# A change to a kernel

A Trainium2 kernel in raw Bass. Each change is traced through the code before it is run; then its result is given, and at the end why.

## The inputs

From the reference program:

~~~python
kernel_name = 'mk_adj_preln_d4_adj_256_09f4ef'
~~~

The reference program's inputs, by name, type and shape:

~~~text
x: float32 [2708, 256]
adj: float32 [2708, 2708]
L0_gnn_Wm: float32 [256, 256]
L0_gnn_al: float32 [64]
L0_gnn_ar: float32 [64]
L1_gnn_gat_W: float32 [3, 256, 256]
L1_gnn_gat_a: float32 [3, 512, 1]
L1_gnn_edge_Wih: float32 [768, 256]
L1_gnn_edge_Whh: float32 [768, 256]
L1_gnn_edge_bih: float32 [768]
L1_gnn_edge_bhh: float32 [768]
L1_gnn_node_Wih: float32 [768, 256]
L1_gnn_node_Whh: float32 [768, 256]
L1_gnn_node_bih: float32 [768]
L1_gnn_node_bhh: float32 [768]
L2_gnn_W: float32 [256, 512]
L3_gnn_W: float32 [256, 256]
L3_gnn_B: float32 [256]
~~~

## The kernel

This version passes the check below. Parts that the changes do not touch are left out, as marked.

~~~python
from contextlib import ExitStack
import numpy as np
import concourse.bass as bass
from concourse import mybir
F32 = mybir.dt.float32
F16 = mybir.dt.float16
BF16 = mybir.dt.bfloat16
FP8 = mybir.dt.float8e4
ALU = mybir.AluOpType
ACT = mybir.ActivationFunctionType
AX = mybir.AxisListType
RMAX = bass.bass_isa.ReduceOp.max
P = 128
def gnn_stack_kernel(nc, t_in, out):
    N, D = t_in["x"].shape[0], 256
    NREAL = out.shape[0]
    NT = N // P
    DC = D // P
    H0, F0 = 4, 64
    C0 = F0 + 1
    H1 = 3
    EPS = 1e-5
    TINY = 1e-30
    NEAR_ZERO = 1e-12
    SLOPE = 0.2
    G0 = [(0, 8), (8, 7), (15, 7)]
# ... lines 27 to 31 left out
    ROUND = 1.5 * 2.0 ** 23
    NORM1 = [(0, 15), (15, NT)]
    NORM2 = [(0, 11), (11, 18), (18, NT)]
    NORM_LAG = 3
    HW_EARLY = 17
    NRING = 5
    NMASK = 29
    MASKED = -240.0
    QUARTER = NT * P // 2
    assert N == NT * P and DC == 2
    with ExitStack() as ctx:
        def sb(name, shape, dt=F32):
            return ctx.enter_context(nc.sbuf_tensor(name, shape, dt))
        sems = {}
        def sem(name):
            if name not in sems:
                sems[name] = ctx.enter_context(nc.semaphore(name))
            return sems[name]
        AT = sb("AT", [P, NT, N], FP8)
        X = sb("X", [P, NT, D])
# ... lines 52 to 55 left out
        junk = scratch[:].bitcast(BF16)
# ... lines 57 to 59 left out
        sens_count = sb("sens_count", [P, len(G0) * NT])
        sens_any = sb("sens_any", [P, 1], mybir.dt.int32)
        AR = 30298
        arena = sb("arena", [P, AR])
        PS = ctx.enter_context(nc.psum_tensor("PS", [P, 8, 512], F32))
        class Arena:
            def __init__(self):
                self.at = 0
# ... lines 68 to 85 left out
        MOV = a0.take(NT, H0, 2, 2 * C0, dt=F16, size=2)
        mask_at = a0.at
        MASK = a0.take(NMASK, 1024, dt=FP8, size=1)
        a0m = Arena()
        a0m.at = mask_at
        HTF = a0m.take(NT, H0 * C0)
        assert a0m.at <= a0.at
        ELB = a0.take(2, 1024)
        STG = a0.take(4, 1024)
        e_at = a0.at
        E = a0.take(8, 4 * C0)
        DA = a0.take(8, 4 * C0)
        a0w = Arena()
        a0w.at = e_at
        WM = a0w.take(DC, D)
        WMT = a0w.take(DC, D)
        TS = a0w.take(3, 4 * 2 * C0)
        HS = a0w.take(2, D)
        HTS = a0w.take(2, D)
        assert a0w.at <= a0.at
        ALR = a0.take(DC, 2 * H0)
        WAL = a0.take(DC, 2 * H0)
        ELR = a0.take(NT, 2 * H0)
        ELC = a0.take(NT * H0)
        NER = a0.take(NT, H0)
        COEF = a0.take(4, NT * H0)
        MX = a0.take(NT * H0)
        ELT = a0.take(P)
        RD = a0.take(8, H0)
        a1 = Arena()
        H32 = a1.take(NT, D)
        HHL = a1.take(NT, 2, D + 2, dt=F16, size=2)
        EB = a1.take(H1, N)
        ab = Arena()
        ab.at = a1.at - H1 * N
        GWT = ab.take(H1 * DC, D)
        AROW = a1.take(2, QUARTER)
        HT1 = AROW[:, 0, 0:4 * P].rearrange("p (s c) -> p s c", s=2)
        WIH = a1.take(DC, 3 * D)
        WHH = a1.take(DC, 3 * D)
        GW = a1.take(H1 * DC, D)
        gru_at = a1.at
        SH = a1.take(4 * P)
        NSS = a1.take(D)
        au = Arena()
        au.at = a1.at - D
        UP = au.take(NT, 3 * H1 + 1, dt=F16, size=2)
        HWS = a1.take(H1, 2, D + 2, dt=F16, size=2)
        TRZ = a1.take(2 * D)
        GT = a1.take(D)
        GN = a1.take(D)
        GD = TRZ[:, 0:D]
        BIAS = a1.take(4 * D, dt=BF16, size=2)
        tmp = Arena()
        tmp.at = gru_at + 4 * P + D
        BR = tmp.take(4 * D)
        BRB = tmp.take(2 * D)
        assert tmp.at <= a1.at - 2 * D
        BP = scratch[:, 0:2 * D].bitcast(BF16)
        a2 = Arena()
        HW = a2.take(2, NT, 2 * (D + 2), dt=F16, size=2)
        MB = a2.take(2, N)
        a2t_at = a2.at
        T = a2.take(NRING, 1024, dt=BF16, size=2)
        PW = a2.take(NRING, 1024, dt=BF16, size=2)
# ... lines 151 to 159 left out
        ES = a2.take(NT, D)
# ... lines 161 to 176 left out
        NEI = a3.take(D)
# ... lines 178 to 181 left out
        MSG = a4.take(NT, D)
# ... lines 183 to 186 left out
        DIST = a4.take(4, 1024)
        RCP = a4.take(2, 1024)
        WT = a4.take(3, 1024)
        DN = sb("DN", [P, NT])
        NOTI = sb("NOTI", [P, P])
        E1 = sb("E1", [P, NT, H1])
        E2 = sb("E2", [P, NT * H1])
        FR = ln[:, 0:H1, :].rearrange("p a b -> p (a b)")
# ... lines 195 to 197 left out
        ET = sb("ET", [P, P])
        ones3 = sb("ones3", [4, P], BF16)
        EP_D = nc.dram_tensor("e_rows", [NT, H1, P], F32, kind="Internal").ap()
        MN_D = nc.dram_tensor("m_rows", [NT, H1, P], F32, kind="Internal").ap()
        H_D = nc.dram_tensor("h_saved", [P, NT, D], F32, kind="Internal").ap()
        HW_D = nc.dram_tensor("hw_saved", [H1, P, NT, 2 * (D + 2)], F16, kind="Internal").ap()
        EL_D = nc.dram_tensor("el_rows", [NT, H0, P], F32, kind="Internal").ap()
        block = ctx.enter_context(nc.Block())
        adjT = t_in["adjT"].rearrange("(j p) i -> j p i", p=P)
        units0 = [(g, h) for g in range(len(G0)) for h in range(H0)]
        chunk0 = [(g, j) for g in range(len(G0)) for j in range(NT)]
        banks_before = {}
        cnt = 0
        for g, (b0, nb) in enumerate(G0):
# ... lines 212 to 216 left out
        def parts_before(q):
            return sum(len(norm_parts[i]) for i in range(q))
        def norm2_blocks(t):
            blocks = []
            for t0, t1 in NORM2[:-1]:
                per_step = 3 if t1 < NT - 6 else 4
                first = t0 + per_step * (t - t1 - NORM_LAG)
                blocks += list(range(max(first, t0), min(first + per_step, t1))) if t >= t1 + NORM_LAG else []
            return blocks
        def row_items(t):
            done = [min(2 * NT, max(0, 2 * NT * s // (NT - 1))) for s in (t - 1, t)]
            return [divmod(i, 2) for i in range(*done)]
        units1 = [(h, g) for h in range(H1) for g in range(len(G0))]
        def layer3_needed(eng):
            eng.wait_ge(sem("flag"), 1)
            return eng.value_load(sens_any[0:1, 0:1], min_val=0, max_val=1)
        def link_on(eng, name):
            s = sem(name)
            state = [0]
            def link(ins):
                state[0] += 1
                ins.then_inc(s, 1)
                eng.wait_ge(s, state[0])
            return link
        @block.sync
        def _(sp):
# ... lines 243 to 246 left out
            def load_chunk(n):
                g, j = chunk0[n]
                b0, nb = G0[g]
                if n >= 4:
                    sp.wait_ge(sem("stg_used"), n - 3)
                    sp.wait_ge(sem("checked"), n - 3)
                sp.dma_start(STG[:, n % 4, 0:nb * P], adjT[j, :, b0 * P:(b0 + nb) * P]
                             ).then_inc(sem(f"stg{n % 4}"), 16)
            def load_el(n):
                g, h = units0[n]
                b0, nb = G0[g]
                if n >= 2:
                    sp.wait_ge(sem("masks_built"), (n - 1) * NT)
                sp.dma_start(ELB[:, n % 2, 0:nb * P].rearrange("p (k q) -> p k q", q=P),
                             EL_D[b0:b0 + nb, h, :].partition_broadcast(P)).then_inc(sem(f"elb{n % 2}"), 16)
# ... lines 262 to 265 left out
            sp.wait_ge(sem("el_rows"), 16)
            load_el(0)
            load_el(1)
            for q in range(4):
                for n in range(NT + 11 * q, NT + 11 * (q + 1)):
                    load_chunk(n)
                load_el(2 + q)
            for n in range(6, len(units0)):
                load_el(n)
            sp.dma_start(A1[:], t_in["gat_a"]).then_inc(sem("w1"), 16)
            sp.dma_start(DN[:], t_in["diag"]).then_inc(sem("dn"), 16)
            sp.wait_ge(sem("bank_full"), banks_before[(len(G0) - 1, H0)] + G0[-1][1])
            sp.dma_start(GWT.rearrange("p (h c) d -> p h c d", h=H1),
                         t_in["gatWT"].rearrange("h (c p) k -> p h c k", p=P)).then_inc(sem("w1"), 16)
            def load_bias(raw, rawb, ih, hh, name):
                sp.dma_start(raw[0:3, 0:3 * D], t_in[ih].partition_broadcast(3)).then_inc(sem(name), 16)
                sp.dma_start(raw[0:3, 3 * D:4 * D], t_in[hh][2 * D:3 * D].partition_broadcast(3)).then_inc(sem(name), 16)
                sp.dma_start(rawb[0:3, :], t_in[hh][0:2 * D].partition_broadcast(3)).then_inc(sem(name), 16)
# ... lines 284 to 298 left out
            def save_products(t):
                sp.wait_ge(sem("hw_lo"), H1 * (t + 1))
                sp.dma_start(HW_D[:, :, t, :].rearrange("h p c -> p h c"),
                             HWS.rearrange("p h a c -> p h (a c)")).then_inc(sem("hw_dma"), 16)
            def load_rows(t, c):
                if t >= 1:
                    sp.wait_ge(sem("rmax"), H1 * (2 * t + c - 1))
                sp.dma_start(AROW[:, c, :], t_in["adj"][t * P:(t + 1) * P, c * QUARTER:(c + 1) * QUARTER]
                             ).then_inc(sem(f"arow{c}"), 16)
            def load_products(h, t0, t1):
                sp.dma_start(HW[:, h % 2, t0:t1, :], HW_D[h, :, t0:t1, :]).then_inc(sem(f"hwb{h % 2}"), 16)
            def load_maxima(h):
                sp.dma_start(MB[:, h % 2, :].rearrange("p (t q) -> p t q", q=P),
                             MN_D[:, h, :].partition_broadcast(P)).then_inc(sem(f"mb{h % 2}"), 16)
# ... lines 313 to 332 left out
            sp.wait_ge(sem("bank_full1"), NT)
            load_products(2, 0, NT)
            load_maxima(2)
            sp.wait_ge(sem("bank_full1"), 2 * NT)
# ... lines 337 to 341 left out
            def write_out(done, before):
                for g, (b0, nb) in enumerate(G0):
                    sp.wait_ge(sem(done), before + b0 + nb)
                    last = b0 + nb == NT
                    full = nb - 1 if last else nb
                    sp.dma_start(out[b0 * P:(b0 + full) * P, :].rearrange("(t p) d -> p t d", p=P),
                                 X[:, b0:b0 + full, :]).then_inc(sem("out"), 16)
                    if last:
                        sp.dma_start(out[(NT - 1) * P:NREAL, :], X[0:NREAL - (NT - 1) * P, NT - 1, :]
                                     ).then_inc(sem("out"), 16)
                sp.wait_ge(sem("out"), 16 * (len(G0) + 1))
            with sp.If(layer3_needed(sp) == 1):
# ... lines 354 to 356 left out
                for m, (g, j) in enumerate(chunk0):
# ... lines 358 to 360 left out
                    sp.dma_start(DIST[:, m % 4, 0:nb * P], adjT[j, :, b0 * P:(b0 + nb) * P]
                                 ).then_inc(sem(f"stg{m % 4}"), 16)
                write_out("x_l3", 0)
            with sp.Else():
                write_out("x_l2", 0)
        @block.gpsimd
        def _(pool):
# ... lines 368 to 379 left out
            for t in range(NT):
                if t >= 3:
                    pool.wait_ge(sem("mov"), t - 2)
                pool.wait_ge(sem("htf"), t + 1)
                pool.tensor_tensor(TS[:, t % 3, :].rearrange("p (h b c) -> p h b c", h=H0, b=2)[:, :, 1, :],
                                   HTF[:, t, :].rearrange("p (h c) -> p h c", c=C0),
                                   COEF[:, 3, t * H0:(t + 1) * H0].unsqueeze(2).to_broadcast([P, H0, C0]),
                                   ALU.mult).then_inc(sem("t_d"), 1)
            for n, (g, h) in enumerate(units0):
                b0, nb = G0[g]
                if n == H0 + 2:
                    pool.wait_ge(sem("sens_max"), 1)
                    pool.partition_all_reduce(small[:, 21:22], small[:, 20:21], P, RMAX).then_inc(sem("sens_gmax"), 1)
                Ev = E[:, 0:nb, :]
                Dv = DA[:, 0:nb, h * C0:(h + 1) * C0]
                co = [COEF[:, q, :].rearrange("p (t h) -> p t h", h=H0)[:, b0:b0 + nb, h:h + 1].to_broadcast([P, nb, C0])
                      for q in range(2)]
# ... lines 397 to 406 left out
                if h == heads - 1:
# ... lines 408 to 413 left out
                    pool.sem_inc(sem("da_used"), 1)
            pool.wait_ge(sem("bank_full"), banks_before[(len(G0) - 1, H0)] + G0[-1][1])
            pool.memset(HHL[:, :, 0, D:D + 2], 1.0).then_inc(sem("hhl_pad"), 1)
            for t in range(NT):
# ... lines 418 to 421 left out
            def gru_tail(count, t, h_blk, trz, n, d):
                pool.wait_ge(sem("n"), count)
                link(pool.tensor_tensor(d, h_blk, n, ALU.subtract))
                link(pool.tensor_scalar(trz[:, D:2 * D], trz[:, D:2 * D], 0.5, 0.5, ALU.mult, ALU.add))
                link(pool.tensor_tensor(d, trz[:, D:2 * D], d, ALU.mult))
                link(pool.tensor_tensor(d, d, n, ALU.add))
                link(pool.tensor_scalar(d, d, DN[:, t:t + 1], 1.0, ALU.mult, ALU.mult))
                pool.tensor_tensor(X[:, t, :], X[:, t, :], d, ALU.add).then_inc(sem("gru_x"), 1)
# ... lines 430 to 439 left out
            pool.wait_ge(sem("bank_full1"), H1 * NT)
# ... lines 441 to 455 left out
        def _(act):
# ... lines 457 to 463 left out
            def norm_sqrt(q, part=0):
                t0, t1 = norm_parts[q][part]
                count = parts_before(q) + part + 1
                act.wait_ge(sem("var"), count)
                act.activation(ln[:, 1, t0:t1], ln[:, 0, t0:t1], ACT.Sqrt).then_inc(sem("sqrt"), 1)
            def norm_ready(q, part=0):
                act.wait_ge(sem("rstd"), parts_before(q) + part + 1)
            def norm_block(q, t, full, high=None):
                act.activation(full[:, t, :], X[:, t, :], ACT.Relu, bias=ln[:, 5, t:t + 1],
                               scale=ln[:, 2, t:t + 1]).then_inc(sem(f"h{q}"), 1)
                if high is not None:
                    act.activation(high[:, t, 0, 0:D], X[:, t, :], ACT.Relu, bias=ln[:, 5, t:t + 1],
                                   scale=ln[:, 2, t:t + 1]).then_inc(sem(f"hi{q}"), 1)
            norm_sqrt(0)
            norm_ready(0)
            def norm(t):
                if t >= 2:
                    act.wait_ge(sem("h_tr"), t - 1)
                act.activation(HS[:, t % 2, :], X[:, t, :], ACT.Relu, bias=ln[:, 5, t:t + 1],
                               scale=ln[:, 2, t:t + 1]).then_inc(sem("h"), 1)
            def ht_out(t):
                act.wait_ge(sem("ht_mm"), t + 1)
                act.activation(HTF[:, t, :].rearrange("p (h c) -> p h c", c=C0)[:, :, 0:F0],
                               PS[:, 2 + t % 2, 0:D].rearrange("p (h c) -> p h c", c=F0), ACT.Copy
                               ).then_inc(sem("htf"), 1)
            norm(0)
            for t in range(NT):
# ... lines 491 to 493 left out
                if t >= 2:
                    act.wait_ge(sem("ht_mm"), t - 1)
                act.activation(HTS[:, t % 2, :], PS[:, t % 2, 0:D], ACT.Copy).then_inc(sem("hT"), 1)
                if t >= 1:
                    ht_out(t - 1)
# ... lines 499 to 505 left out
                act.activation(MOV[:, t, :, 0, :], TS[:, t % 3, :].rearrange("p (h c) -> p h c", h=H0), ACT.Copy
                               ).then_inc(sem("mov_hi"), 1)
            pos = 0
            casts = list(range(NT, 3 * NT))
            for g, (b0, nb) in enumerate(G0):
                for u in range(H0 + 1):
                    if g == 0 and u < 4:
                        for n in casts[11 * u:11 * (u + 1)]:
                            gg, j = chunk0[n]
                            bb, nn = G0[gg]
                            act.wait_ge(sem(f"stg{n % 4}"), 16 * (n // 4 + 1))
                            act.activation(AT[:, j, bb * P:(bb + nn) * P], STG[:, n % 4, 0:nn * P], ACT.Copy, saturate=False
                                           ).then_inc(sem("stg_used"), 1)
                    if u == 0:
                        if g >= 1:
                            act.wait_ge(sem("da_used"), g)
# ... lines 522 to 525 left out
                    if g == 0 and u == 0:
                        act.wait_ge(sem("mov"), NT)
                    for k in range(nb):
                        act.wait_ge(sem("bank_full"), banks_before[(g, u)] + k + 1)
                        act.activation((DA if u == 0 else E)[:, k, :], PS[:, k, 0:4 * C0], ACT.Copy
                                       ).then_inc(sem("bank_free"), 1)
            def turn_mask(g, j):
                blk = AT[:, j, G0[g][0] * P:(G0[g][0] + G0[g][1]) * P]
                act.activation(blk, blk, ACT.Copy, scale=-MASKED, bias=MASKED, saturate=False).then_inc(sem("ab"), 1)
            norm_ready(1, 0)
            for t in range(NT + 1):
# ... lines 537 to 589 left out
                            act.wait_ge(sem("p_used"), m - NRING + 1)
                        act.activation(PW[:, m % NRING, 0:nb * P], T[:, m % NRING, 0:nb * P], ACT.Exp, scale=LN2
                                       ).then_inc(sem("p_exp"), 1)
# ... lines 593 to 649 left out
        def _(dve):
            link = link_on(dve, "dve_chain")
            def norm_stats(q, t):
                dve.bn_stats(stats[:, t, :], X[:, t, :]).then_inc(sem("st"), 1)
                dve.wait_ge(sem("st"), q * NT + t + 1)
                dve.bn_aggr(mv[:, t, :], stats[:, t, :]).then_inc(sem("ag"), 1)
            def norm_scales(q, part=0):
# ... lines 657 to 668 left out
                dve.scalar_tensor_tensor(out=row[5], in0=mv[:, t0:t1, 0], scalar=-1.0, in1=row[2],
                                         op0=ALU.mult, op1=ALU.mult).then_inc(sem("rstd"), 1)
            for t in range(NT):
                if t == 0:
                    dve.wait_ge(sem("x_in"), 32)
                norm_stats(0, t)
            norm_scales(0)
            def count_sensitive(n):
                nb = G0[chunk0[n][0]][1]
                if n >= 1:
                    dve.wait_ge(sem("checked"), n)
                dve.scalar_tensor_tensor(out=junk[:, 0:nb * P], in0=STG[:, n % 4, 0:nb * P], scalar=1.0,
                                         in1=STG[:, n % 4, 0:nb * P], op0=ALU.is_lt, op1=ALU.logical_and,
                                         accum_out=sens_count[:, n:n + 1]).then_inc(sem("checked"), 1)
            dve.wait_ge(sem("rstd"), 1)
            for t in range(8):
                nb = G0[0][1]
                dve.wait_ge(sem(f"stg{t % 4}"), 16 * (t // 4 + 1))
                dve.tensor_copy(AT[:, t, 0:nb * P], STG[:, t % 4, 0:nb * P], saturate=False).then_inc(sem("stg_used"), 1)
                count_sensitive(t)
            dve.wait_ge(sem("wal_mm"), 1)
            dve.tensor_copy(WAL, PS[:, 4, 0:2 * DC * H0].rearrange("p (c n) -> p c n", c=DC)).then_inc(sem("wal"), 1)
            for t in range(8, NT):
                nb = G0[0][1]
                dve.wait_ge(sem(f"stg{t % 4}"), 16 * (t // 4 + 1))
                dve.tensor_copy(AT[:, t, 0:nb * P], STG[:, t % 4, 0:nb * P], saturate=False).then_inc(sem("stg_used"), 1)
                count_sensitive(t)
            dve.wait_ge(sem("ht_mm"), NT)
# ... lines 697 to 703 left out
            CO = [COEF[:, q, :].rearrange("p (t h) -> p t h", h=H0) for q in range(4)]
# ... lines 705 to 714 left out
            def low_part(t):
                dve.wait_ge(sem("mov_hi"), t + 1)
                dve.tensor_tensor(MOV[:, t, :, 1, :], TS[:, t % 3, :].rearrange("p (h c) -> p h c", h=H0),
                                  MOV[:, t, :, 0, :], ALU.subtract).then_inc(sem("mov"), 1)
            for t in range(NT):
                if t >= 3:
                    dve.wait_ge(sem("mov"), t - 2)
                dve.wait_ge(sem("htf"), t + 1)
                dve.tensor_tensor(TS[:, t % 3, :].rearrange("p (h b c) -> p h b c", h=H0, b=2)[:, :, 0, :],
# ... lines 724 to 728 left out
            low_part(NT - 1)
            dve.wait_ge(sem("mov"), NT)
            dve.wait_ge(sem("t_d"), NT)
            def reciprocals(g, heads):
                dve.wait_ge(sem("e_used"), g * H0 + heads)
                RDg = RD[:, 0:G0[g][1], 0:heads]
                link(dve.tensor_scalar(RDg, DA[:, 0:G0[g][1], :].rearrange("p k (h c) -> p k h c", c=C0)
                                       [:, :, 0:heads, F0], TINY, None, ALU.max))
                dve.reciprocal(RDg, RDg).then_inc(sem("rden0"), 1)
            for n, (g, h) in enumerate(units0):
                b0, nb = G0[g]
                dve.wait_ge(sem(f"elb{n % 2}"), 16 * (n // 2 + 1))
                for j in range(NT):
                    m = n * NT + j
                    if g >= 1 and h == 0:
                        dve.wait_ge(sem("stg_used"), g * NT + j + 1)
                    if g == 0 and h == 0 and j == 0:
                        dve.wait_ge(sem("stg_used"), NT)
                    if m >= NMASK:
                        n_old, j_old = divmod(m - NMASK, NT)
                        g_old, h_old = units0[n_old]
                        if j_old < NT - 1:
                            dve.wait_ge(sem("mask_used"), n_old * (NT - 1) + j_old + 1)
                        else:
                            dve.wait_ge(sem("bank_full"), banks_before[(g_old, h_old + 1)] + G0[g_old][1])
                    dve.scalar_tensor_tensor(out=MASK[:, m % NMASK, 0:nb * P], in0=ELB[:, n % 2, 0:nb * P],
                                             scalar=NER[:, j, h:h + 1], in1=AT[:, j, b0 * P:(b0 + nb) * P],
                                             op0=ALU.is_gt, op1=ALU.mult, saturate=False).then_inc(sem("masks_built"), 1)
                    if n == len(units0) - 1 and 3 <= j < 3 + NORM1[0][1]:
                        if j == 3:
                            dve.wait_ge(sem("da_used"), len(G0) - 1)
                        norm_stats(1, j - 3)
                    if g == 0 and j % 2 == 1:
                        nn = NT + h * NT // 2 + j // 2
                        dve.wait_ge(sem(f"stg{nn % 4}"), 16 * (nn // 4 + 1))
                        count_sensitive(nn)
                if n == H0:
                    dve.wait_ge(sem("checked"), len(chunk0))
                    dve.tensor_reduce(small[:, 20:21], sens_count[:], AX.X, ALU.max).then_inc(sem("sens_max"), 1)
                if n == H0 + 3:
                    dve.wait_ge(sem("sens_gmax"), 1)
                    dve.tensor_scalar(sens_any[:], small[:, 21:22], 0.0, None, ALU.is_gt).then_inc(sem("flag"), 1)
                if h == 0 and g >= 1:
                    reciprocals(g - 1, H0)
            norm_scales(1, 0)
            reciprocals(len(G0) - 1, H0 - 1)
            dve.wait_ge(sem("bank_full"), banks_before[(len(G0) - 1, 1)])
            for t in range(NT):
                blk = AT[:, t, t * P:(t + 1) * P]
                dve.tensor_tensor(blk, blk, NOTI[:], ALU.mult, saturate=False).then_inc(sem("diag0"), 1)
            g, h = units0[-1]
            b0, nb = G0[g]
# ... lines 781 to 793 left out
            link(dve.tensor_tensor(Xh, Xh, Dv[:, :, 0:F0], ALU.add))
            dve.wait_ge(sem("da_used"), len(G0))
            dve.sem_inc(sem("x_l0"), 1)
            dve.wait_ge(sem("u_mm"), 1)
# ... lines 798 to 806 left out
            def bias_sum(br, brb, loaded, count):
                dve.wait_ge(sem(loaded), count)
                link(dve.tensor_tensor(br[0:3, 0:2 * D], br[0:3, 0:2 * D], brb[0:3, :], ALU.add))
            def bias_part(k, br, bp, bias):
                link(dve.tensor_copy(bp[0:3, :], br[0:3, :]))
                if k < 2:
                    link(dve.tensor_tensor(br[0:3, :], br[0:3, :], bp[0:3, :], ALU.subtract))
                if k == 0:
                    ins = dve.tensor_scalar(bias[0:3, :], bp[0:3, :], ident[0:3, 0:1], None, ALU.mult)
                else:
                    ins = dve.scalar_tensor_tensor(out=bias[0:3, :], in0=bp[0:3, :], scalar=ident[0:3, k:k + 1],
                                                   in1=bias[0:3, :], op0=ALU.mult, op1=ALU.add)
                link(ins)
# ... lines 820 to 853 left out
            def row_max(t, c):
                dve.wait_ge(sem(f"arow{c}"), 16 * (t + 1))
                if t // (NT // 2) == c:
                    dve.wait_ge(sem("row_diag"), t + 1)
                for h in range(H1):
                    if t + c + h > 0:
                        dve.wait_ge(sem("rmax"), H1 * (2 * t + c) + h)
                    dve.tensor_tensor_reduce(junk, AROW[:, c, :],
                                             EB[:, h, c * QUARTER:(c + 1) * QUARTER], 1.0, 0.0, ALU.mult, ALU.max,
                                             M2[:, t, c, h:h + 1]).then_inc(sem("rmax"), 1)
            def gru_new(count, t, trz, gt):
                dve.wait_ge(sem("trz"), count)
                dve.wait_ge(sem("nb_mm"), count)
                if count >= 2:
                    dve.wait_ge(sem("n"), count - 1)
                nb_bank = PS[:, 3 + t % 2, :]
                link(dve.scalar_tensor_tensor(out=gt, in0=trz[:, 0:D], scalar=1.0, in1=nb_bank[:, D:2 * D],
                                              op0=ALU.add, op1=ALU.mult))
                dve.scalar_tensor_tensor(out=gt, in0=gt, scalar=0.5, in1=nb_bank[:, 0:D],
                                         op0=ALU.mult, op1=ALU.add).then_inc(sem("u"), 1)
# ... lines 874 to 892 left out
            def denominators(h, t0, t1, loads):
                dve.wait_ge(sem(f"hwb{h % 2}"), 16 * loads)
                w = HW[:, h % 2, t0:t1, :]
                f = FRv[:, t0:t1, h:h + 1]
                link(dve.tensor_copy(w[:, :, D:D + 1], f))
                dve.tensor_tensor(w[:, :, 2 * D + 2:2 * D + 3], f, w[:, :, D:D + 1], ALU.subtract
                                  ).then_inc(sem("hw_f"), 1)
            def attention_out(n):
                h, g = units1[n]
                b0, nb = G0[g]
                for k0 in range(0, nb, 4):
                    k1 = min(k0 + 4, nb)
                    dve.wait_ge(sem("bank_full1"), h * NT + b0 + k1)
                    link(dve.tensor_scalar(ln[:, 3, k0:k1], PS[:, k0:k1, D], TINY, float(H1), ALU.max, ALU.mult))
                    link(dve.reciprocal(ln[:, 4, k0:k1], ln[:, 3, k0:k1]))
                    for k in range(k0, k1):
                        if h == 0:
                            ins = dve.tensor_scalar(ES[:, b0 + k, :], PS[:, k, 0:D], ln[:, 4, k:k + 1], None, ALU.mult)
                        else:
                            ins = dve.scalar_tensor_tensor(out=ES[:, b0 + k, :], in0=PS[:, k, 0:D],
                                                           scalar=ln[:, 4, k:k + 1], in1=ES[:, b0 + k, :],
                                                           op0=ALU.mult, op1=ALU.add)
                        ins.then_inc(sem("es_done"), 1)
            m = 0
            for n, (h, g) in enumerate(units1):
# ... lines 918 to 923 left out
                for j in range(NT):
                    if m >= NRING:
                        dve.wait_ge(sem("p_exp"), m - NRING + 1)
                    dve.scalar_tensor_tensor(out=T[:, m % NRING, 0:nb * P], in0=MB[:, h % 2, b0 * P:(b0 + nb) * P],
                                             scalar=E1[:, j, h:h + 1], in1=AT[:, j, b0 * P:(b0 + nb) * P],
                                             op0=ALU.add, op1=ALU.min).then_inc(sem("t_built"), 1)
                    if n == 0 and j == 3:
                        denominators(0, HW_EARLY, NT, 2)
# ... lines 932 to 934 left out
                        bias_sum(BR2, BRB2, "bn", 48)
                    if n == 7 and j in (7, 11, 15):
                        bias_part((j - 7) // 4, BR2, BP2, BIAS2)
                    if j == 2 and n >= 1:
                        attention_out(n - 1)
                    m += 1
            attention_out(len(units1) - 1)
            dve.sem_inc(sem("bias_n"), 1)
            dve.wait_ge(sem("p_used"), H1 * len(G0) * NT)
            def low_half(t):
                dve.wait_ge(sem("h2"), t + 1)
                dve.wait_ge(sem("hi2"), t + 1)
                dve.tensor_tensor(HHL2[:, t, 1, 0:D], H2[:, t, :], HHL2[:, t, 0, 0:D], ALU.subtract
                                  ).then_inc(sem("lo2"), 1)
            for t in range(NT + 1):
                if t < NT:
                    link(dve.tensor_scalar(AT[:, t, :], AT[:, t, :], 0.0, None, ALU.is_equal, saturate=False))
                    blk = AT[:, t, t * P:(t + 1) * P]
                    dve.scalar_tensor_tensor(out=blk, in0=ident[:], scalar=DN[:, t:t + 1], in1=blk, op0=ALU.mult,
                                             op1=ALU.add, saturate=False).then_inc(sem("at_back"), 1)
                if t >= 1:
                    gru_new(NT + t, t - 1, TRZ2, GT2)
# ... lines 957 to 990 left out
                def weights(m, nb):
                    dve.wait_ge(sem("sens"), m + 1)
                    if m >= 3:
                        dve.wait_ge(sem("w_used"), m - 2)
                    dve.scalar_tensor_tensor(out=WT[:, m % 3, 0:nb * P], in0=DIST[:, m % 4, 0:nb * P], scalar=1.0,
                                             in1=RCP[:, m % 2, 0:nb * P], op0=ALU.is_lt, op1=ALU.mult
                                             ).then_inc(sem("w_built"), 1)
# ... lines 998 to 1017 left out
        def _(pe):
# ... lines 1019 to 1025 left out
            def transposes(t):
                pe.wait_ge(sem("h"), t + 1)
                if t >= 2:
                    pe.wait_ge(sem("hT"), t - 1)
                for c in range(DC):
                    ins = pe.transpose(PS[:, t % 2, c * P:(c + 1) * P], HS[:, t % 2, c * P:(c + 1) * P], ident[:])
                ins.then_inc(sem("h_tr"), 1)
# ... lines 1033 to 1048 left out
            pe.wait_ge(sem("elc"), 1)
            pe.transpose(PS[0:NT * H0, 6, 0:P], ELC, ident[:]).then_inc(sem("elT_mm"), 1)
            pe.wait_ge(sem("el_t"), 1)
            pe.wait_ge(sem("mov"), NT)
            for g, (b0, nb) in enumerate(G0):
                for j in range(NT):
                    pe.wait_ge(sem("stg_used"), g * NT + j + 1)
                    for k in range(nb):
                        if j == 0 and g >= 1:
                            pe.wait_ge(sem("bank_free"), min(banks_before[(g, 0)], banks_before[(g, 0)] - G0[g - 1][1] + k + 1))
                        for q in range(2):
                            ins = pe.matmul(PS[:, k, 0:4 * C0], AT[:, j, (b0 + k) * P:(b0 + k + 1) * P],
                                            MOV[:, j, :, q, C0:2 * C0], start=(j == 0 and q == 0),
                                            stop=(j == NT - 1 and q == 1))
                        if j == NT - 1:
                            ins.then_inc(sem("bank_full"), 1)
                for h in range(H0):
                    n = g * H0 + h
                    for j in range(NT):
                        m = n * NT + j
                        pe.wait_ge(sem("masks_built"), m + 1)
                        for k in range(nb):
                            if j == 0:
                                pe.wait_ge(sem("bank_free"), banks_before[(g, h)] + k + 1)
                            ins = pe.matmul(PS[:, k, 0:4 * C0], MASK[:, m % NMASK, k * P:(k + 1) * P],
                                            MOV[:, j, h, :, :].rearrange("p q c -> p (q c)"), start=(j == 0), stop=(j == NT - 1))
                            if j == NT - 1:
                                ins.then_inc(sem("bank_full"), 1)
                        if j < NT - 1:
                            ins.then_inc(sem("mask_used"), 1)
            pe.wait_ge(sem("w1"), 32)
            pe.wait_ge(sem("bank_free"), banks_before[(len(G0) - 1, H0)] + G0[-1][1])
            for kc in range(DC):
                for h in range(H1):
# ... lines 1083 to 1086 left out
            def h1_transposes(t):
                pe.wait_ge(sem("h1"), t + 1)
                if t >= 2:
                    pe.wait_ge(sem("h1T"), t - 1)
                for c in range(DC):
                    ins = pe.transpose(PS[:, t % 2, c * P:(c + 1) * P], H32[:, t, c * P:(c + 1) * P], ident[:])
                ins.then_inc(sem("h1_tr"), 1)
# ... lines 1094 to 1163 left out
            pe.wait_ge(sem("mt"), 1)
            pe.wait_ge(sem("hw_lo"), H1 * NT)
            pe.wait_ge(sem("u"), NT)
            m = 0
            for h in range(H1):
                pe.wait_ge(sem("hw_f"), [1, 3, 4][h])
                for g, (b0, nb) in enumerate(G0):
                    for j in range(NT):
                        pe.wait_ge(sem("p_exp"), m + 1)
                        if m == HW_EARLY:
                            pe.wait_ge(sem("hw_f"), 2)
                        for k in range(nb):
                            if j == 0 and (h, g) != (0, 0):
                                nb_old = G0[g - 1][1]
                                pe.wait_ge(sem("es_done"), h * NT + b0 - nb_old + min(k + 1, nb_old))
                            weights, w = PW[:, m % NRING, k * P:(k + 1) * P], HW[:, h % 2, j, :]
                            pe.matmul(PS[:, k, 0:D + 1], weights, w[:, 0:D + 1], start=(j == 0), stop=False)
                            ins = pe.matmul(PS[:, k, 0:D + 1], weights, w[:, D + 2:2 * D + 3], start=False,
                                            stop=(j == NT - 1))
                            if j == NT - 1:
                                ins.then_inc(sem("bank_full1"), 1)
                            elif k == nb - 1:
                                ins.then_inc(sem("p_used"), 1)
                        if j == NT - 1:
                            pe.wait_ge(sem("bank_full1"), h * NT + b0 + nb)
                            pe.sem_inc(sem("p_used"), 1)
                        m += 1
            pe.wait_ge(sem("wn"), 32)
            pe.wait_ge(sem("h_back"), 16)
            def node_transposes(t):
                if t >= 2:
                    pe.wait_ge(sem("sh"), NT + t - 1)
                bank = 0 if t % 2 == 0 else 5
                for c in range(DC):
                    pe.transpose(PS[:, bank, c * P:(c + 1) * P], ES[:, t, c * P:(c + 1) * P], ident[:])
                for c in range(DC):
                    ins = pe.transpose(PS[:, bank, (DC + c) * P:(DC + c + 1) * P], H32B[:, t, c * P:(c + 1) * P], ident[:])
                ins.then_inc(sem("tb"), 1)
# ... lines 1202 to 1242 left out
                def h3_transposes(t):
                    pe.wait_ge(sem("h3"), t + 1)
                    if t >= 2:
                        pe.wait_ge(sem("h3T"), t - 1)
                    for c in range(DC):
                        ins = pe.transpose(PS[:, t % 2, c * P:(c + 1) * P], H3[:, t, c * P:(c + 1) * P], ident[:])
                    ins.then_inc(sem("h3_tr"), 1)
# ... lines 1250 to 1281 left out
def kernel(**inputs):
# ... lines 1283 to 1288 left out
    def padded_to(a, rows, cols):
        out = _np.zeros((rows, cols), a.dtype)
        out[:a.shape[0], :a.shape[1]] = a
        return out
# ... lines 1293 to 1319 left out
    t_in = {k: nc.dram_tensor(f"in_{k}", v.shape, _mybir.dt.from_np(v.dtype), kind="ExternalInput").ap()
            for k, v in arrays.items()}
    out = nc.dram_tensor("out", (n, a["x"].shape[1]), _mybir.dt.float32, kind="ExternalOutput").ap()
# ... lines 1323 to 1326 left out
~~~

## The check

Each version is built for the chip and then run in the instruction-level simulator with its race detector on. The run must end, and the outputs must be finite and agree with the reference within bounds. A version can fail by a data race, a semaphore race, a deadlock, NaN or inf, wrong values, a read of memory that it has not written, or a refusal by the build. The simulator fills memory that was never written with NaN and refuses most reads of bytes that still belong to an earlier tile. The race detector takes semaphore waits and drains, with what follows from them, as order. Queue order serves between TensorE's matmuls and transposes, except in the row-tile case below; on another engine it does not order a compute instruction's write after an earlier compute instruction's read, whatever the distance. It also counts as data races, when nothing orders them, two engines on one PSUM bank and 32-partition quadrant, reads included; two matmuls from different row tiles of one tiling mode into one bank and quadrant; and two Pool instructions in which different Q7 cores both read or both write the same 16 partitions, the cores being counted from each operand's start partition. A wait on an engine's compute instruction covers its earlier compute instructions. Most reads of SBUF or PSUM bytes last written under another tensor's name are refused, padding included.

## Change 1, to the kernel above

~~~diff
--- before.py
+++ after.py
@@ -223,6 +223,15 @@
                 first = t0 + per_step * (t - t1 - NORM_LAG)
                 blocks += list(range(max(first, t0), min(first + per_step, t1))) if t >= t1 + NORM_LAG else []
             return blocks
+        casts_before = {}
+        n = NT
+        for g, counts in enumerate([(8, 4, 5, 3, 2), (8, 4, 4, 3, 3)]):
+            for u, c in enumerate(counts):
+                casts_before[(g, u)] = list(range(n, n + c))
+                n += c
+        assert n == len(chunk0)
+        def rounds(size):
+            return ([list(range(size))] + [[j] for j in range(size, NT - size)] + [list(range(NT - size, NT))])
         def row_items(t):
             done = [min(2 * NT, max(0, 2 * NT * s // (NT - 1))) for s in (t - 1, t)]
             return [divmod(i, 2) for i in range(*done)]
@@ -247,9 +256,11 @@
             def load_chunk(n):
                 g, j = chunk0[n]
                 b0, nb = G0[g]
-                if n >= 4:
+                if 4 <= n < NT + 4:
                     sp.wait_ge(sem("stg_used"), n - 3)
                     sp.wait_ge(sem("checked"), n - 3)
+                if n >= NT + 4:
+                    sp.wait_ge(sem("summed"), n - 3 - NT)
                 sp.dma_start(STG[:, n % 4, 0:nb * P], adjT[j, :, b0 * P:(b0 + nb) * P]
                              ).then_inc(sem(f"stg{n % 4}"), 16)
             def load_el(n):
@@ -266,12 +277,12 @@
             sp.wait_ge(sem("el_rows"), 16)
             load_el(0)
             load_el(1)
-            for q in range(4):
-                for n in range(NT + 11 * q, NT + 11 * (q + 1)):
-                    load_chunk(n)
-                load_el(2 + q)
-            for n in range(6, len(units0)):
-                load_el(n)
+            for g in range(len(G0) - 1):
+                for u in range(H0 + 1):
+                    for n in casts_before[(g, u)]:
+                        load_chunk(n)
+                    if 2 + g * (H0 + 1) + u < len(units0):
+                        load_el(2 + g * (H0 + 1) + u)
             sp.dma_start(A1[:], t_in["gat_a"]).then_inc(sem("w1"), 16)
             sp.dma_start(DN[:], t_in["diag"]).then_inc(sem("dn"), 16)
             sp.wait_ge(sem("bank_full"), banks_before[(len(G0) - 1, H0)] + G0[-1][1])
@@ -387,9 +398,13 @@
                                    ALU.mult).then_inc(sem("t_d"), 1)
             for n, (g, h) in enumerate(units0):
                 b0, nb = G0[g]
-                if n == H0 + 2:
+                if n == 2 * H0 + 2:
                     pool.wait_ge(sem("sens_max"), 1)
                     pool.partition_all_reduce(small[:, 21:22], small[:, 20:21], P, RMAX).then_inc(sem("sens_gmax"), 1)
+                for c in (casts_before.get((g, 0), []) if h == 0 else []) + casts_before.get((g, h + 1), []):
+                    v = STG[:, c % 4, 0:G0[chunk0[c][0]][1] * P]
+                    pool.wait_ge(sem("below"), c - NT + 1)
+                    pool.tensor_tensor(v, v, junk[:, 0:v.shape[1]], ALU.mult).then_inc(sem("product"), 1)
                 Ev = E[:, 0:nb, :]
                 Dv = DA[:, 0:nb, h * C0:(h + 1) * C0]
                 co = [COEF[:, q, :].rearrange("p (t h) -> p t h", h=H0)[:, b0:b0 + nb, h:h + 1].to_broadcast([P, nb, C0])
@@ -506,16 +521,28 @@
                 act.activation(MOV[:, t, :, 0, :], TS[:, t % 3, :].rearrange("p (h c) -> p h c", h=H0), ACT.Copy
                                ).then_inc(sem("mov_hi"), 1)
             pos = 0
-            casts = list(range(NT, 3 * NT))
+            def magnitudes(n):
+                v = STG[:, n % 4, 0:G0[chunk0[n][0]][1] * P]
+                act.wait_ge(sem("product"), n - NT + 1)
+                act.activation(v, v, ACT.Abs, accum_out=sens_count[:, n:n + 1]).then_inc(sem("summed"), 1)
             for g, (b0, nb) in enumerate(G0):
                 for u in range(H0 + 1):
-                    if g == 0 and u < 4:
-                        for n in casts[11 * u:11 * (u + 1)]:
-                            gg, j = chunk0[n]
-                            bb, nn = G0[gg]
-                            act.wait_ge(sem(f"stg{n % 4}"), 16 * (n // 4 + 1))
-                            act.activation(AT[:, j, bb * P:(bb + nn) * P], STG[:, n % 4, 0:nn * P], ACT.Copy, saturate=False
-                                           ).then_inc(sem("stg_used"), 1)
+                    for n in casts_before.get((g, u), []):
+                        gg, j = chunk0[n]
+                        bb, nn = G0[gg]
+                        act.wait_ge(sem(f"stg{n % 4}"), 16 * (n // 4 + 1))
+                        act.activation(AT[:, j, bb * P:(bb + nn) * P], STG[:, n % 4, 0:nn * P], ACT.Copy, saturate=False
+                                       ).then_inc(sem("stg_used"), 1)
+                        if n == NT:
+                            act.wait_ge(sem("checked"), NT)
+                        else:
+                            act.wait_ge(sem("product"), n - NT)
+                        act.activation(junk[:, 0:nn * P], STG[:, n % 4, 0:nn * P], ACT.Relu, scale=-1.0, bias=1.0
+                                       ).then_inc(sem("below"), 1)
+                        if n > NT:
+                            magnitudes(n - 1)
+                        if n == len(chunk0) - 1:
+                            magnitudes(n)
                     if u == 0:
                         if g >= 1:
                             act.wait_ge(sem("da_used"), g)
@@ -680,15 +707,9 @@
                 dve.scalar_tensor_tensor(out=junk[:, 0:nb * P], in0=STG[:, n % 4, 0:nb * P], scalar=1.0,
                                          in1=STG[:, n % 4, 0:nb * P], op0=ALU.is_lt, op1=ALU.logical_and,
                                          accum_out=sens_count[:, n:n + 1]).then_inc(sem("checked"), 1)
-            dve.wait_ge(sem("rstd"), 1)
-            for t in range(8):
-                nb = G0[0][1]
-                dve.wait_ge(sem(f"stg{t % 4}"), 16 * (t // 4 + 1))
-                dve.tensor_copy(AT[:, t, 0:nb * P], STG[:, t % 4, 0:nb * P], saturate=False).then_inc(sem("stg_used"), 1)
-                count_sensitive(t)
             dve.wait_ge(sem("wal_mm"), 1)
             dve.tensor_copy(WAL, PS[:, 4, 0:2 * DC * H0].rearrange("p (c n) -> p c n", c=DC)).then_inc(sem("wal"), 1)
-            for t in range(8, NT):
+            for t in range(NT):
                 nb = G0[0][1]
                 dve.wait_ge(sem(f"stg{t % 4}"), 16 * (t // 4 + 1))
                 dve.tensor_copy(AT[:, t, 0:nb * P], STG[:, t % 4, 0:nb * P], saturate=False).then_inc(sem("stg_used"), 1)
@@ -758,14 +779,11 @@
                         if j == 3:
                             dve.wait_ge(sem("da_used"), len(G0) - 1)
                         norm_stats(1, j - 3)
-                    if g == 0 and j % 2 == 1:
-                        nn = NT + h * NT // 2 + j // 2
-                        dve.wait_ge(sem(f"stg{nn % 4}"), 16 * (nn // 4 + 1))
-                        count_sensitive(nn)
-                if n == H0:
-                    dve.wait_ge(sem("checked"), len(chunk0))
+                if n == 2 * H0 + 1:
+                    dve.wait_ge(sem("checked"), NT)
+                    dve.wait_ge(sem("summed"), len(chunk0) - NT)
                     dve.tensor_reduce(small[:, 20:21], sens_count[:], AX.X, ALU.max).then_inc(sem("sens_max"), 1)
-                if n == H0 + 3:
+                if n == len(units0) - 1:
                     dve.wait_ge(sem("sens_gmax"), 1)
                     dve.tensor_scalar(sens_any[:], small[:, 21:22], 0.0, None, ALU.is_gt).then_inc(sem("flag"), 1)
                 if h == 0 and g >= 1:
@@ -900,8 +918,8 @@
             def attention_out(n):
                 h, g = units1[n]
                 b0, nb = G0[g]
-                for k0 in range(0, nb, 4):
-                    k1 = min(k0 + 4, nb)
+                for k0 in range(0, nb, 2):
+                    k1 = min(k0 + 2, nb)
                     dve.wait_ge(sem("bank_full1"), h * NT + b0 + k1)
                     link(dve.tensor_scalar(ln[:, 3, k0:k1], PS[:, k0:k1, D], TINY, float(H1), ALU.max, ALU.mult))
                     link(dve.reciprocal(ln[:, 4, k0:k1], ln[:, 3, k0:k1]))
@@ -935,7 +953,7 @@
                         bias_sum(BR2, BRB2, "bn", 48)
                     if n == 7 and j in (7, 11, 15):
                         bias_part((j - 7) // 4, BR2, BP2, BIAS2)
-                    if j == 2 and n >= 1:
+                    if j == 4 and n >= 1:
                         attention_out(n - 1)
                     m += 1
             attention_out(len(units1) - 1)
@@ -1049,33 +1067,35 @@
             pe.wait_ge(sem("elc"), 1)
             pe.transpose(PS[0:NT * H0, 6, 0:P], ELC, ident[:]).then_inc(sem("elT_mm"), 1)
             pe.wait_ge(sem("el_t"), 1)
-            pe.wait_ge(sem("mov"), NT)
             for g, (b0, nb) in enumerate(G0):
-                for j in range(NT):
-                    pe.wait_ge(sem("stg_used"), g * NT + j + 1)
+                for js in rounds(2):
+                    pe.wait_ge(sem("stg_used"), g * NT + js[-1] + 1)
+                    if g == 0:
+                        pe.wait_ge(sem("mov"), js[-1] + 1)
                     for k in range(nb):
-                        if j == 0 and g >= 1:
+                        if js[0] == 0 and g >= 1:
                             pe.wait_ge(sem("bank_free"), min(banks_before[(g, 0)], banks_before[(g, 0)] - G0[g - 1][1] + k + 1))
-                        for q in range(2):
-                            ins = pe.matmul(PS[:, k, 0:4 * C0], AT[:, j, (b0 + k) * P:(b0 + k + 1) * P],
-                                            MOV[:, j, :, q, C0:2 * C0], start=(j == 0 and q == 0),
-                                            stop=(j == NT - 1 and q == 1))
-                        if j == NT - 1:
+                        for j in js:
+                            for q in range(2):
+                                ins = pe.matmul(PS[:, k, 0:4 * C0], AT[:, j, (b0 + k) * P:(b0 + k + 1) * P],
+                                                MOV[:, j, :, q, C0:2 * C0], start=(j == 0 and q == 0),
+                                                stop=(j == NT - 1 and q == 1))
+                        if js[-1] == NT - 1:
                             ins.then_inc(sem("bank_full"), 1)
                 for h in range(H0):
-                    n = g * H0 + h
-                    for j in range(NT):
-                        m = n * NT + j
-                        pe.wait_ge(sem("masks_built"), m + 1)
+                    m = (g * H0 + h) * NT
+                    for js in rounds(4):
+                        pe.wait_ge(sem("masks_built"), m + js[-1] + 1)
                         for k in range(nb):
-                            if j == 0:
+                            if js[0] == 0:
                                 pe.wait_ge(sem("bank_free"), banks_before[(g, h)] + k + 1)
-                            ins = pe.matmul(PS[:, k, 0:4 * C0], MASK[:, m % NMASK, k * P:(k + 1) * P],
-                                            MOV[:, j, h, :, :].rearrange("p q c -> p (q c)"), start=(j == 0), stop=(j == NT - 1))
-                            if j == NT - 1:
-                                ins.then_inc(sem("bank_full"), 1)
-                        if j < NT - 1:
-                            ins.then_inc(sem("mask_used"), 1)
+                            for j in js:
+                                ins = pe.matmul(PS[:, k, 0:4 * C0], MASK[:, (m + j) % NMASK, k * P:(k + 1) * P],
+                                                MOV[:, j, h, :, :].rearrange("p q c -> p (q c)"), start=(j == 0), stop=(j == NT - 1))
+                                if j == NT - 1:
+                                    ins.then_inc(sem("bank_full"), 1)
+                                elif k == nb - 1:
+                                    ins.then_inc(sem("mask_used"), 1)
             pe.wait_ge(sem("w1"), 32)
             pe.wait_ge(sem("bank_free"), banks_before[(len(G0) - 1, H0)] + G0[-1][1])
             for kc in range(DC):
@@ -1164,30 +1184,30 @@
             pe.wait_ge(sem("mt"), 1)
             pe.wait_ge(sem("hw_lo"), H1 * NT)
             pe.wait_ge(sem("u"), NT)
-            m = 0
             for h in range(H1):
                 pe.wait_ge(sem("hw_f"), [1, 3, 4][h])
                 for g, (b0, nb) in enumerate(G0):
-                    for j in range(NT):
-                        pe.wait_ge(sem("p_exp"), m + 1)
-                        if m == HW_EARLY:
+                    m = (h * len(G0) + g) * NT
+                    for js in rounds(2):
+                        pe.wait_ge(sem("p_exp"), m + js[-1] + 1)
+                        if m + js[-1] == HW_EARLY:
                             pe.wait_ge(sem("hw_f"), 2)
                         for k in range(nb):
-                            if j == 0 and (h, g) != (0, 0):
+                            if js[0] == 0 and (h, g) != (0, 0):
                                 nb_old = G0[g - 1][1]
                                 pe.wait_ge(sem("es_done"), h * NT + b0 - nb_old + min(k + 1, nb_old))
-                            weights, w = PW[:, m % NRING, k * P:(k + 1) * P], HW[:, h % 2, j, :]
-                            pe.matmul(PS[:, k, 0:D + 1], weights, w[:, 0:D + 1], start=(j == 0), stop=False)
-                            ins = pe.matmul(PS[:, k, 0:D + 1], weights, w[:, D + 2:2 * D + 3], start=False,
-                                            stop=(j == NT - 1))
-                            if j == NT - 1:
-                                ins.then_inc(sem("bank_full1"), 1)
-                            elif k == nb - 1:
-                                ins.then_inc(sem("p_used"), 1)
-                        if j == NT - 1:
+                            for j in js:
+                                weights, w = PW[:, (m + j) % NRING, k * P:(k + 1) * P], HW[:, h % 2, j, :]
+                                pe.matmul(PS[:, k, 0:D + 1], weights, w[:, 0:D + 1], start=(j == 0), stop=False)
+                                ins = pe.matmul(PS[:, k, 0:D + 1], weights, w[:, D + 2:2 * D + 3], start=False,
+                                                stop=(j == NT - 1))
+                                if j == NT - 1:
+                                    ins.then_inc(sem("bank_full1"), 1)
+                                elif k == nb - 1:
+                                    ins.then_inc(sem("p_used"), 1)
+                        if js[-1] == NT - 1:
                             pe.wait_ge(sem("bank_full1"), h * NT + b0 + nb)
                             pe.sem_inc(sem("p_used"), 1)
-                        m += 1
             pe.wait_ge(sem("wn"), 32)
             pe.wait_ge(sem("h_back"), 16)
             def node_transposes(t):
~~~

### Trace

1. The hunks, in order, with NT = 22 and G0 = (0,8),(8,7),(15,7).
- Tables: `casts_before` splits chunks 22..65 over (g,u); `rounds(size)` groups j.
- SP `load_chunk`: for n >= 26 the wait becomes `summed`.
- SP issue order: chunk loads are interleaved with `load_el` over g = 0,1 and u = 0..4.
- Pool: all-reduce moves to n = 10; new in-place product on STG with junk, semaphores `below`, `product`.
- ACT: casts are spread over (g,u); new Relu to junk, Abs with accumulator into sens_count, semaphore `summed`.
- DVE: the `rstd` wait and first cast loop are removed; counting of chunks >= 22 is removed; `sens_max` moves to n = 9, `flag` to n = 11.
- DVE `attention_out`: pairs of banks, called at j = 4.
- PE layer 0: the whole `mov` wait becomes per round; rounds(2) and rounds(4).
- PE layer 1: rounds(2) over PW and HW.

2. Tables. g = 0 counts (8,4,5,3,2): chunks 22-29, 30-33, 34-38, 39-41, 42-43. g = 1 counts (8,4,4,3,3): 44-51, 52-55, 56-59, 60-62, 63-65. The sum ends at 66, so the assert holds. rounds(2) is [0,1],[2]..[19],[20,21]; rounds(4) is [0..3],[4]..[17],[18..21]; each j occurs once.

3. STG reuse. Chunk 26 takes the slot of 22 and waits `summed` >= 1; chunk 65 waits `summed` >= 40, which is chunk 61's increment. Chunks 22..25 still wait `stg_used` and `checked` for 18..21. `summed` is incremented by the Abs, after the cast, Relu and product of that chunk. The slot is free at each load.

4. junk and the in-place product. Is junk overwritten while Pool reads it? ACT's Relu for n > 22 first runs `act.wait_ge(sem("product"), n - NT)`, covering the product of n-1; for n = 22 it waits `checked` >= 22, covering all DVE writes. Pool waits `below` >= c-21 before writing STG, and this covers ACT's earlier cast read. The Abs waits `product` >= n-21. Values: x < 1 and x nonzero gives a positive |x(1-x)|; x >= 1 gives 0; both agree with the old test for greater than zero.
The operands are SBUF only, legal on Pool and ACT. junk is bf16 and 896 columns are needed, while `row_max` already writes QUARTER = 1408.

5. SP order against the DVE masks. The new loop issues chunks of (g,u), then `load_el(2 + 5g + u)`. `load_el(n)` starts with `sp.wait_ge(sem("masks_built"), (n - 1) * NT)`. Running it:
- (0,0): chunks 22-29, load_el(2), wait 22, unit 0 built. Unit 0 needs `stg_used` >= 22, from DVE itself.
- (0,1): chunks 30-33, load_el(3), wait 44. Mask 43 needs mask 14 used, so PE is in unit 0, which needs the DA evacuation; ACT does that after casts 22-29.
- (0,3): chunks 39-41, load_el(5), wait 88, units 0..3, all of group 0.
- (0,4): chunks 42,43, load_el(6), wait 110, unit 4 of group 1. It needs `stg_used` >= 44, and 43 is already loaded ahead of this wait.
Group 0 therefore gets through.

6. Pool keeps up there? At unit 0 it does the products 22-29 and 30-33, at unit 1 34-38, and so on. The E evacuation at u = 1 precedes ACT's casts of (0,2), so Pool's unit 0 combine can finish. At unit 4 it takes 44-55 after unit 3, whose division needs `reciprocals(0, H0)`, issued by DVE after unit 4's masks; these need only chunks up to 43. No cycle shows in the printed lines.

7. Group 1 in the same way.
- (1,0): chunks 44-51, load_el(7), wait 132, units 0..5.
- (1,1): chunks 52-55, load_el(8), wait 154, units 0..6.
- (1,2): chunks 56-59, load_el(9), wait 176, units 0..7, still group 1.
- (1,3): chunks 60-62, then 2+5+3 = 10 < 12, so load_el(10), wait (10-1)*22 = 198, units 0..8.
Unit 8 is (g=2, h=0). Does its mask building need chunks not yet loaded? DVE runs `if g >= 1 and h == 0: dve.wait_ge(sem("stg_used"), g * NT + j + 1)`. At j = 19 that is 64; at j = 21 it is 66.
`stg_used` gets 22 increments from DVE and one per ACT cast. With chunks up to 62 loaded it can reach 63. The cast of chunk 63 waits `stg3` >= 16*(63//4+1) = 256, and its load is issued by SP only in (1,4), after load_el(10).

8. Is there another source? `load_chunk` is called for n >= 22 only in this loop, and the other stg increments, of DIST, come much later on the same SP queue. `masks_built` comes only from DVE and stops at 8*22+19 = 195, below 198. SP waits for 198, DVE waits for `stg_used` 64, ACT waits for chunk 63, and that load sits behind SP's wait. The cycle is closed on every schedule. The former code loaded all chunks to 65 by q = 3, before `load_el(5)`, so its later waits never stood ahead of a chunk.

9. Remaining places, DVE. The removed `rstd` wait preceded the first junk write; where stats and mv lie is in left-out lines, and so is the body of norm_scales in part, so nothing is concluded. The `mov` split: ACT's MOV loop stands after its ht loop, so `mov` >= 2 through `mov_hi` covers the earlier ACT reads of banks 0..3, as far as printed; each MOV[:, j] is covered by `mov` >= j+1.

10. Mask ring: the last round needs masks up to j = 21, whose slots were those of j = 14 in the unit before, already used. `mask_used` rises in j order at k = nb-1. PW ring: exp of j = 21 needs j = 16 used, a single round done before [20,21]. HW_EARLY = 17 is a single round, so its equality test is met. `attention_out` at j = 4: T for m+4 needs `p_exp` >= m, all from the previous group, and the bank pairs wait on `bank_full1` in k order. These close.

11. Weighing. The forecast is a deadlock in layer 0, at DVE unit 8, j = 19, with SP held at `masks_built` 198 before chunk 63. It is certain from printed lines. The unresolved `rstd` removal is only a possible race depending on unseen placement, and ranks below it.

Verdict before the run: it deadlocks (chance of passing: 3 in 100).

### Result

The version deadlocked.

~~~text
DeadlockException: Deadlock detected!
simulate(): machine quiescent with 65 timeline(s) still parked — deadlock:
  core 0 I-10270: parked on SemWait { wait: SyncWait { sync_type: semaphore, id: 159, ant_name: Some("bank_free"), wait_mode: sem_ge_imm, wait_value: Some(69), wait_reg: None }, receive_overhead_ns: 29 }
  core 0 I-102
~~~

## Trying a fix

Steps 7 and 8 hold this fault: `load_el(10)` stands before chunk 63. `bank_free` 69 is likely PE's wait at group 2, bank 0 (`banks_before` is left out), for the evacuation behind ACT's held cast. The message is cut. `load_el(10)` must follow chunk 65.

~~~diff
--- before.py
+++ after.py
@@ -282,6 +282,8 @@
                     for n in casts_before[(g, u)]:
                         load_chunk(n)
-                    if 2 + g * (H0 + 1) + u < len(units0):
+                    if 2 + g * (H0 + 1) + u < 2 * H0 + 2:
                         load_el(2 + g * (H0 + 1) + u)
+            for n in range(2 * H0 + 2, len(units0)):
+                load_el(n)
             sp.dma_start(A1[:], t_in["gat_a"]).then_inc(sem("w1"), 16)
             sp.dma_start(DN[:], t_in["diag"]).then_inc(sem("dn"), 16)
~~~

The loop now issues `load_el` 2 to 9, whose waits need units 0 to 7, for which DVE itself waits `stg_used` up to 44; chunks 63 to 65 follow 62, then `load_el(10)` and `load_el(11)`. Chunk 65 needs `summed` 40, which Pool and ACT reach without unit 8. Each row still loads once. The hidden risk is a race from the removed `rstd` wait or a wait in left-out lines; it weighs moderately, since the run had reached group 2. Chance of passing: 80 in 100.

The patched version passed the check.

The pass confirms that moving `load_el(10)` behind chunk 65 ends the deadlock; the patched version was not run on a chip. The patch cures the fault. It gives up only the place of row 10 between chunks 62 and 63. The try guessed, marked as likely, at the left-out `banks_before`. The removed `rstd` wait passed with the whole, but no run tested it alone. The printed lines show no other place to mend.

## Why change 1 failed

A load must not queue behind a wait that needs that load. The rule comes from the code: one queue runs SP's waits and loads in order. Before the change every chunk was issued ahead of `load_el(5)`, so no later wait could hold one back.

The ring is in the program's own semaphores. The Trainium skill's page on debugging hangs lists unsatisfiable waits as a cause, so a chip would hang too; not run.

The trace in hindsight. The forecast of the trace was right. Steps 7 and 8 decided it, and they hold. The stop of TensorE behind ACT is a consequence that the trace did not name. Step 6 on the division, and step 9 on the early PSUM reads and the `rstd` wait, rested on left-out lines. The patched version keeps the `rstd` removal, the split `mov` wait, the product chain and the rounds. It passed as a whole, under the checker only, and none of these was tested alone.

To carry over. When loads with waits are interleaved on one queue, compute for each wait the last producer step it demands, and check that nothing which that step or a step before it needs, directly or through another engine, is loaded later on the same queue. Recheck this where one index runs over five units per group and the other over four heads.
